# PSUM placement and PE ordering of the root-weight product (block 4) in phases 1 and 2, with the matching evacuation waits

A Trainium2 kernel in raw Bass, reviewed for correctness before it was run.

## The reference

~~~python
import numpy as np
import jax
import jax.numpy as jnp
def _softmax(x, axis=-1):
    return jax.nn.softmax(x, axis=axis)
def _gelu(x):
    return jax.nn.gelu(x, approximate=True)
def _silu(x):
    return jax.nn.silu(x)
def _sigmoid(x):
    return jax.nn.sigmoid(x)
def _layernorm(x, axis=-1, eps=1e-05):
    m = jnp.mean(x, axis=axis, keepdims=True)
    v = jnp.var(x, axis=axis, keepdims=True)
    return (x - m) / jnp.sqrt(v + eps)
def _scatter_add(tgt, idx, src, axis=0):
    return tgt.at[idx].add(src)
def _segment_sum(src, seg, n):
    return jax.ops.segment_sum(src, seg, n)
kernel_name = 'mk_gps_d1_gnn_r8_b07dec'
def setup_inputs(seed: int=0):
    np.random.seed(seed)
    _w = jnp.asarray
    def _rec_inputs():
        import jax
        import jax.numpy as jnp
        _gk = jax.random.key(seed)
        x = -0.0003713 + 1 * jax.random.normal(jax.random.fold_in(_gk, 1), (6250, 256), jnp.float32)
        _s = jax.random.randint(jax.random.fold_in(_gk, 2), (100000,), 0, 6250, jnp.int32)
        _d = jax.random.randint(jax.random.fold_in(_gk, 3), (100000,), 0, 6250, jnp.int32)
        _loop = jnp.arange(6250, dtype=jnp.int32)
        src = jnp.concatenate([_s, _d, _loop])
        dst = jnp.concatenate([_d, _s, _loop])
        _o = jnp.argsort(dst, stable=True)
        src = src[_o]
        dst = dst[_o]
        edge_type_8 = jax.random.randint(jax.random.fold_in(_gk, 12), (206250,), 0, 8, jnp.int32)
        return (x, src, dst, edge_type_8)
    x, src, dst, edge_type_8 = _rec_inputs()
    def _L0_gnn_setup():
        import jax, jax.numpy as jnp
        import numpy as np
        N_NODES = 6250
        N_EDGES = 37500
        N_REL = 8
        D = 256
        N_LAYERS = 3
        def _rgcn_layer(x, W, root, bias, src, dst, seg):
            agg = jax.ops.segment_sum(x[src], seg, num_segments=N_REL * N_NODES)
            agg = agg.reshape(N_REL, N_NODES, -1)
            return jnp.einsum('rnd,rde->ne', agg, W) + x @ root + bias
        key = jax.random.key(seed)
        k1, k2, k3, k4, k5 = jax.random.split(key, 5)
        x = jax.random.normal(k1, (N_NODES, D), dtype=jnp.float32)
        scale = 1.0 / np.sqrt(D)
        weights = jax.random.normal(k2, (N_LAYERS, N_REL, D, D), dtype=jnp.float32) * scale
        roots = jax.random.normal(k3, (N_LAYERS, D, D), dtype=jnp.float32) * scale
        biases = jnp.zeros((N_LAYERS, D), dtype=jnp.float32)
        edge_index = jax.random.randint(k4, (2, N_EDGES), 0, N_NODES, dtype=jnp.int64)
        edge_type = jax.random.randint(k5, (N_EDGES,), 0, N_REL, dtype=jnp.int64)
        return {'x': x, 'weights': weights, 'roots': roots, 'biases': biases, 'edge_index': edge_index, 'edge_type': edge_type}
    _L0_gnn_all = _L0_gnn_setup()
    _L0_gnn_in = {k: v for k, v in _L0_gnn_all.items() if k in ('weights', 'roots', 'biases')}
    del _L0_gnn_all
    def _L0_mix_setup():
        import jax, jax.numpy as jnp
        import numpy as np
        B, N, C = (8, 1024, 256)
        HEADS, DH, KR = (8, 32, 4)
        INNER = HEADS * DH
        FF = 4 * C
        EPS = 1e-05
        def layernorm(x, g, b):
            mu = jnp.mean(x, axis=-1, keepdims=True)
            var = jnp.mean((x - mu) ** 2, axis=-1, keepdims=True)
            return (x - mu) * jax.lax.rsqrt(var + EPS) * g + b
        key = jax.random.key(seed)
        ks = jax.random.split(key, 16)
        s = 0.02
        return {'x': jax.random.normal(ks[0], (B, N, C), jnp.float32), 'ln1_g': jnp.ones((C,), jnp.float32), 'ln1_b': jnp.zeros((C,), jnp.float32), 'Wx': jax.random.normal(ks[1], (C, INNER), jnp.float32) * s, 'bx': jnp.zeros((INNER,), jnp.float32), 'Wq': jax.random.normal(ks[2], (DH, KR), jnp.float32) * s, 'Wk': jax.random.normal(ks[3], (DH, KR), jnp.float32) * s, 'Wv': jax.random.normal(ks[4], (DH, DH), jnp.float32) * s, 'Wo': jax.random.normal(ks[5], (INNER, C), jnp.float32) * s, 'bo': jnp.zeros((C,), jnp.float32), 'ln2_g': jnp.ones((C,), jnp.float32), 'ln2_b': jnp.zeros((C,), jnp.float32), 'W1': jax.random.normal(ks[6], (C, FF), jnp.float32) * s, 'b1': jnp.zeros((FF,), jnp.float32), 'W2': jax.random.normal(ks[7], (FF, C), jnp.float32) * s, 'b2': jnp.zeros((C,), jnp.float32)}
    _L0_mix_all = _L0_mix_setup()
    _L0_mix_in = {k: v for k, v in _L0_mix_all.items() if k in ('ln1_g', 'ln1_b', 'Wx', 'bx', 'Wq', 'Wk', 'Wv', 'Wo', 'bo', 'ln2_g', 'ln2_b', 'W1', 'b1', 'W2', 'b2')}
    del _L0_mix_all
    def _L0_ffn_setup():
        import jax, jax.numpy as jnp
        import numpy as np
        NUM_EXPERTS = 8
        TOP_K = 2
        B, S, D = (8, 1024, 256)
        def _moe(tokens, router_w, w1, b1, w2, b2):
            N = tokens.shape[0]
            E = router_w.shape[0]
            logits = tokens.astype(jnp.float32) @ router_w.astype(jnp.float32).T
            probs = jax.nn.softmax(logits, axis=-1)
            rw, re = jax.lax.top_k(probs, TOP_K)
            if TOP_K > 1:
                rw = rw / jnp.maximum(rw.sum(-1, keepdims=True), 1e-12)
            rw = rw.astype(tokens.dtype)
            combine = jnp.zeros((N, E), tokens.dtype).at[jnp.arange(N)[:, None], re].set(rw)
            out = tokens
            for e in range(E):
                h = jax.nn.gelu(tokens @ w1[e] + b1[e], approximate=False)
                y = h @ w2[e] + b2[e]
                out = out + combine[:, e:e + 1] * y
            return out
        key = jax.random.key(seed)
        ks = jax.random.split(key, 4)
        scale = 1.0 / np.sqrt(D).astype(np.float32)
        return {'input_embeddings': jax.random.normal(ks[0], (B, S, D), jnp.float32), 'router_w': jax.random.normal(ks[1], (NUM_EXPERTS, D), jnp.float32) * scale, 'w1': jax.random.normal(ks[2], (NUM_EXPERTS, D, D), jnp.float32) * scale, 'b1': jnp.zeros((NUM_EXPERTS, D), jnp.float32), 'w2': jax.random.normal(ks[3], (NUM_EXPERTS, D, D), jnp.float32) * scale, 'b2': jnp.zeros((NUM_EXPERTS, D), jnp.float32)}
    _L0_ffn_all = _L0_ffn_setup()
    _L0_ffn_in = {k: v for k, v in _L0_ffn_all.items() if k in ('router_w', 'w1', 'b1', 'w2', 'b2')}
    del _L0_ffn_all
    return {'x': x, 'src': src, 'dst': dst, 'edge_type_8': edge_type_8, 'L0_gnn_weights': _L0_gnn_in['weights'], 'L0_gnn_roots': _L0_gnn_in['roots'], 'L0_gnn_biases': _L0_gnn_in['biases'], 'L0_mix_ln1_g': _L0_mix_in['ln1_g'], 'L0_mix_ln1_b': _L0_mix_in['ln1_b'], 'L0_mix_Wx': _L0_mix_in['Wx'], 'L0_mix_bx': _L0_mix_in['bx'], 'L0_mix_Wq': _L0_mix_in['Wq'], 'L0_mix_Wk': _L0_mix_in['Wk'], 'L0_mix_Wv': _L0_mix_in['Wv'], 'L0_mix_Wo': _L0_mix_in['Wo'], 'L0_mix_bo': _L0_mix_in['bo'], 'L0_mix_ln2_g': _L0_mix_in['ln2_g'], 'L0_mix_ln2_b': _L0_mix_in['ln2_b'], 'L0_mix_W1': _L0_mix_in['W1'], 'L0_mix_b1': _L0_mix_in['b1'], 'L0_mix_W2': _L0_mix_in['W2'], 'L0_mix_b2': _L0_mix_in['b2'], 'L0_ffn_router_w': _L0_ffn_in['router_w'], 'L0_ffn_w1': _L0_ffn_in['w1'], 'L0_ffn_b1': _L0_ffn_in['b1'], 'L0_ffn_w2': _L0_ffn_in['w2'], 'L0_ffn_b2': _L0_ffn_in['b2']}
def reference(x, src, dst, edge_type_8, L0_gnn_weights, L0_gnn_roots, L0_gnn_biases, L0_mix_ln1_g, L0_mix_ln1_b, L0_mix_Wx, L0_mix_bx, L0_mix_Wq, L0_mix_Wk, L0_mix_Wv, L0_mix_Wo, L0_mix_bo, L0_mix_ln2_g, L0_mix_ln2_b, L0_mix_W1, L0_mix_b1, L0_mix_W2, L0_mix_b2, L0_ffn_router_w, L0_ffn_w1, L0_ffn_b1, L0_ffn_w2, L0_ffn_b2):
    import jax
    import jax.numpy as jnp
    def _L0_gnn_ref(x, weights, roots, biases, edge_index, edge_type):
        import jax, jax.numpy as jnp
        import numpy as np
        N_NODES = 6250
        N_EDGES = 37500
        N_REL = 8
        D = 256
        N_LAYERS = 3
        def _rgcn_layer(x, W, root, bias, src, dst, seg):
            agg = jax.ops.segment_sum(x[src], seg, num_segments=N_REL * N_NODES)
            agg = agg.reshape(N_REL, N_NODES, -1)
            return jnp.einsum('rnd,rde->ne', agg, W) + x @ root + bias
        src, dst = (edge_index[0], edge_index[1])
        seg = edge_type * N_NODES + dst
        h = x
        for l in range(N_LAYERS - 1):
            h = jax.nn.relu(_rgcn_layer(h, weights[l], roots[l], biases[l], src, dst, seg))
        h = jax.nn.sigmoid(_rgcn_layer(h, weights[-1], roots[-1], biases[-1], src, dst, seg))
        return h
    def _L0_mix_ref(x, ln1_g, ln1_b, Wx, bx, Wq, Wk, Wv, Wo, bo, ln2_g, ln2_b, W1, b1, W2, b2):
        import jax, jax.numpy as jnp
        import numpy as np
        B, N, C = (8, 1024, 256)
        HEADS, DH, KR = (8, 32, 4)
        INNER = HEADS * DH
        FF = 4 * C
        EPS = 1e-05
        def layernorm(x, g, b):
            mu = jnp.mean(x, axis=-1, keepdims=True)
            var = jnp.mean((x - mu) ** 2, axis=-1, keepdims=True)
            return (x - mu) * jax.lax.rsqrt(var + EPS) * g + b
        b, n, c = x.shape
        h = layernorm(x, ln1_g, ln1_b)
        xm = h @ Wx + bx
        xm = xm.reshape(b, n, HEADS, DH).transpose(0, 2, 1, 3)
        q = jax.nn.softmax(xm @ Wq, axis=-1)
        k = jax.nn.softmax(xm @ Wk, axis=-2)
        v = xm @ Wv
        kv = jnp.einsum('bhnr,bhnd->bhrd', k, v)
        qkv = jnp.einsum('bhnr,bhrd->bhnd', q, kv)
        attn = qkv.transpose(0, 2, 1, 3).reshape(b, n, INNER) @ Wo + bo
        fx = attn + x
        h2 = layernorm(fx, ln2_g, ln2_b)
        m = jax.nn.gelu(h2 @ W1 + b1, approximate=False) @ W2 + b2
        return m + fx
    def _L0_ffn_ref(input_embeddings, router_w, w1, b1, w2, b2):
        import jax, jax.numpy as jnp
        import numpy as np
        NUM_EXPERTS = 8
        TOP_K = 2
        B, S, D = (8, 1024, 256)
        def _moe(tokens, router_w, w1, b1, w2, b2):
            N = tokens.shape[0]
            E = router_w.shape[0]
            logits = tokens.astype(jnp.float32) @ router_w.astype(jnp.float32).T
            probs = jax.nn.softmax(logits, axis=-1)
            rw, re = jax.lax.top_k(probs, TOP_K)
            if TOP_K > 1:
                rw = rw / jnp.maximum(rw.sum(-1, keepdims=True), 1e-12)
            rw = rw.astype(tokens.dtype)
            combine = jnp.zeros((N, E), tokens.dtype).at[jnp.arange(N)[:, None], re].set(rw)
            out = tokens
            for e in range(E):
                h = jax.nn.gelu(tokens @ w1[e] + b1[e], approximate=False)
                y = h @ w2[e] + b2[e]
                out = out + combine[:, e:e + 1] * y
            return out
        b, s, d = input_embeddings.shape
        tokens = input_embeddings.reshape(b * s, d)
        return _moe(tokens, router_w, w1, b1, w2, b2).reshape(b, s, d)
    edge_index = jnp.stack([src, dst])
    xn = _layernorm(x, axis=-1)
    x = x + _L0_gnn_ref(xn, L0_gnn_weights, L0_gnn_roots, L0_gnn_biases, edge_index, edge_type_8) + _L0_mix_ref(xn[None], L0_mix_ln1_g, L0_mix_ln1_b, L0_mix_Wx, L0_mix_bx, L0_mix_Wq, L0_mix_Wk, L0_mix_Wv, L0_mix_Wo, L0_mix_bo, L0_mix_ln2_g, L0_mix_ln2_b, L0_mix_W1, L0_mix_b1, L0_mix_W2, L0_mix_b2)[0]
    x = x + _L0_ffn_ref(_layernorm(x, axis=-1)[None], L0_ffn_router_w, L0_ffn_w1, L0_ffn_b1, L0_ffn_w2, L0_ffn_b2)[0]
    return x
_drawn_inputs = setup_inputs
def setup_inputs(seed=0):
    import zlib
    import numpy as np
    out = dict(_drawn_inputs(seed))
    spreads = {'L0_gnn_biases': (0.0, 0.763),
     'L0_mix_ln1_g': (1.0, 0.6),
     'L0_mix_ln1_b': (0.0, 0.8),
     'L0_mix_bx': (0.0, 0.8),
     'L0_mix_bo': (0.0, 0.567),
     'L0_mix_ln2_g': (1.0, 0.6),
     'L0_mix_ln2_b': (0.0, 2.0),
     'L0_mix_b1': (0.0, 1.262),
     'L0_mix_b2': (0.0, 0.527),
     'L0_ffn_b1': (0.0, 0.499),
     'L0_ffn_b2': (0.0, 0.335)}
    factors = {'L0_mix_Wx': 8.0, 'L0_mix_Wq': 8.0, 'L0_mix_Wk': 8.0, 'L0_mix_Wv': 8.0, 'L0_mix_Wo': 8.0}
    for name, (base, spread) in spreads.items():
        noise = np.random.default_rng([zlib.crc32(name.encode()), seed]).standard_normal(out[name].shape)
        drawn = base * np.exp(spread * noise) if base else spread * noise
        out[name] = jnp.asarray(drawn.astype(out[name].dtype))
    for name, factor in factors.items():
        out[name] = (out[name] * factor).astype(out[name].dtype)
    return out
~~~

## The kernel before

This version failed with a data race:

~~~text
PsumBankConflict: PSUM bank conflict (core 0): Activation READ(ps_a) and the earlier PE WRITE(ps_a) both use PSUM bank 5, partitions 0-31, and nothing orders them: the earlier instruction is PE instruction #3583 and engine Activation is only synchronized with PE instructions through #3581. Two engines may not access one 2048-byte PSUM bank within the same 32-partition quadrant at the same time, reads included and whether or not their bytes overlap (here partitions 0-124 on PE and 0-31 on Activation): the bank is one single-ported RAM per partition and the hardware does not arbitrate. On trn2 the NEFF runs to completion and NRT reports TRAINIUM_NC_ERROR_TYPE_PSUM_COLLISION (NRT_EXEC_COMPLETED_WITH_ERR, code 1004), a colliding read can return corrupted data and a colliding Activation or DVE write is mostly dropped; measured for every pairing of a PE write, an Activation read or write and a DVE read or write in one block, clean across quadrants and across banks. Order the two with a semaphore wait, or put them on different banks. (neuron-cc's scheduler fences such pairs, in a pass concourse does not run; Tile serializes the accesses to each PSUM bank.)
Prior Instruction I-79596 :  PE Matmult out=[dt.float32@ps_a_set+256:[[512, 125], [1, 256]]] in=[dt.float32@W_set+4352:[[4608, 128], [1, 256]], dt.float32@hT0_set+128:[[256, 128], [1, 125]]] start_tensor_calc=False stop_tensor_calc=True tile_size=(128, 128) tile_position=(0, 0)  update:S[y_done]++1
[cut]
~~~

Parts that the change does not touch are left out, as marked.

~~~python
import numpy as np
import concourse.bass as bass
from concourse import mybir
from concourse.alu_op_type import AluOpType as ALU
from contextlib import ExitStack
FP32 = mybir.dt.float32
I32 = mybir.dt.int32
U32 = mybir.dt.uint32
ACT = mybir.ActivationFunctionType
AX = mybir.AxisListType
EPS = 1e-5
WIN = 125
WIN_A = 112
TILE = 128
TILES = 4
RING = 8
STATIC = 7
FIRST = 3
HALF = 2
LN1 = 5
def gps_program(nc, t):
    nodes, D = t["x"].shape
    edges = t["src"].shape[0]
    R = t["L0_gnn_weights"].shape[1]
    ROWS = R + 1
    K = D // 128
    NW = nodes // WIN
    assert nodes % WIN == 0 and NW % 2 == 0 and NW % LN1 == 0
    body_edges = TILE * TILES * RING
    BODIES = -(-edges // body_edges)
    CHUNKS = BODIES * RING
    UNITS = CHUNKS
    FILLED = -(-edges // (TILE * TILES))
    LAST_CHUNKS = FILLED - (BODIES - 1) * RING
    NT = CHUNKS * TILES
    TB = -(-NT // 128)
# ... lines 37 to 40 left out
    H, DH = 8, 32
    KR = t["L0_mix_Wq"].shape[1]
    HK = H * KR
    FF = t["L0_mix_W1"].shape[1]
    FJ = FF // 128
    E = t["L0_ffn_w1"].shape[0]
    PADDED = 1 << 20
    QK = 4 * KR
    BDW = 2 * QK + 128
    table = [nc.dram_tensor(f"table{l}", [nodes * R, D], FP32).ap() for l in range(3)]
    table_nodes = [a.rearrange("(n r) d -> n (r d)", r=R) for a in table]
    base_dram = [nc.dram_tensor(f"base{l}", [nodes, D], FP32).ap() for l in (1, 2)]
    xn_dram = nc.dram_tensor("xn_scratch", [nodes, D], FP32).ap()
    res_dram = nc.dram_tensor("res_scratch", [nodes, D], FP32).ap()
    with ExitStack() as ctx:
        ctx.enter_context(nc.allow_non_contiguous_dma(reason="a few vectors go to a feature a partition"))
        def sb(name, shape, dt=FP32):
            return ctx.enter_context(nc.sbuf_tensor(name, shape, dt))
        def sem(name):
            return ctx.enter_context(nc.semaphore(name))
# ... lines 61 to 74 left out
        W = sb("W", [128, K, ROWS * D])
# ... lines 76 to 99 left out
        NV = 5 * K + FJ + 2 * E * K
# ... lines 101 to 109 left out
        VW = D + 1
# ... lines 111 to 130 left out
        GB = FJ // K
# ... lines 132 to 149 left out
        NB_INTS = NW + 3
        LAST, MORE, PASSES, FREES = 0, NW, 2 * NW, 2 * NW + 1
# ... lines 152 to 154 left out
        PREP = TB * 128
# ... lines 156 to 161 left out
        SP_ = max(n for n in range(1, 129) if edges % n == 0)
# ... lines 163 to 172 left out
        def ps(name, shape):
            return ctx.enter_context(nc.psum_tensor(name, shape, FP32))
        ps_out = [ps(f"ps_out{i}", [128, 512]) for i in range(2)]
        nodes_now = [ps_out[1 - i][:, D:D + WIN] for i in range(2)]
        nodes_next = [ps_out[1 - i][:, D + WIN:D + 2 * WIN] for i in range(2)]
        ps_tr = ps("ps_tr", [128, 512])
        ps_y = [ps(f"ps_y{i}", [128, 512]) for i in range(2)]
        ps_a = ps("ps_a", [128, 512])
        ps_b = ps("ps_b", [128, 512])
        ps_c = ps("ps_c", [128, 512])
        waits_apart = sem("waits_apart")
        consts_made = sem("consts_made")
# ... lines 185 to 216 left out
        y_evac_act = sem("y_evac_act")
        y_evac_dve = sem("y_evac_dve")
        table_stored = [sem(f"table_stored{i}") for i in range(2)]
        gathered = [[sem(f"gathered{s}_{h}") for h in range(TILES // HALF)] for s in range(RING)]
# ... lines 221 to 260 left out
        act_done = sem("act_done")
        down_done = sem("down_done")
        acc_done = sem("acc_done")
        out_stored = [sem(f"out_stored{i}") for i in range(2)]
        class Chain:
            def __init__(self, s, eng):
                self.s, self.eng, self.n = s, eng, 0
            def __call__(self, ins, base=0):
                self.n += 1
                ins.then_inc(self.s, 1)
                self.eng.wait_ge(self.s, base + self.n)
        EDGE_DMAS = (3 if full_blocks else 2) * 3 + 3
        N_MIX = 3 + 5 + 3 + 2 + 4 * 3 + 1
        def apart(eng):
            eng.sem_inc(waits_apart, 1)
        def stored_before(phase, turn, parity=0):
            whole = 32 if phase == 0 else 48
            earlier = (32 + 48 * (phase - 1)) * (NW // 2) if phase else 0
            return earlier + turn * whole + (4 * 16 * phase if parity else 0)
        S_CHAIN, P2_CHAIN, P3_CHAIN, R_CHAIN = 3, 15, 13, 9
        block = ctx.enter_context(nc.Block())
        def read_int(eng, at, top):
            ap = bounds[0:1, bass.ds(at, 1)] if not isinstance(at, int) else bounds[0:1, at:at + 1]
            return eng.value_load(ap, min_val=0, max_val=top)
        PREP_AT, ROWS_AT = 6, 7
        BOUNDS_AT = ROWS_AT + TB + 2
        LAST_TOP = (UNITS - 1) * NW
        MORE_TOP = 3 * NW * UNITS + 1
        def window(w):
            return (w, w % 2, w // 2)
        def products_before(phase, w):
            return w * 4 if phase == 0 else 4 * NW + ((phase - 1) * NW + w) * 5
        def dve_blocks_before(phase, w):
            return w if phase == 0 else NW + ((phase - 1) * NW + w) * 2
        def windows(eng, body, tail):
            last = None
            for w in range(NW):
                cur = window(w)
                body(cur, last)
                last = cur
            tail(last)
        ORDERS = [(1, 0, 2, 3)] + [(1, 0, 4, 2, 3)] * 2
        BANK = [(ps_y[0], ps_y[1], ps_b, ps_c)] + [(ps_y[0], ps_y[1], ps_y[0], ps_y[1], spare[:, D:2 * D])
                                                   for spare in (ps_tr, ps_a)]
        @block.sync
        def _(sp):
            for i in range(1, 4):
                sp.dma_start(x_bufs[i][:, :], t["x"][i * WIN:(i + 1) * WIN, :]).then_inc(x0_loaded[i], 16)
            sp.wait_ge(x0_loaded[3], 16)
            for b in range(4):
                sp.wait_ge(W0_loaded[b], 16 * K)
            sp.wait_ge(prep_zeroed, 1)
            for name, dst in (("src", prep_i), ("edge_type_8", prep_t), ("dst", prep_d)):
                a = t[name]
                v = dst[:, 0:TB * 128].rearrange("p (b f) -> p b f", f=128)
                if full_blocks:
                    sp.dma_start(v[:, 0:full_blocks, :], a[0:full_blocks * 128 * TILE]
                                 .rearrange("(b p f) -> p b f", p=128, f=TILE)).then_inc(edges_loaded, 16)
                sp.dma_start(v[0:last_rows, full_blocks, :],
                             a[full_blocks * 128 * TILE:full_tiles * TILE]
                             .rearrange("(p f) -> p f", f=TILE)).then_inc(edges_loaded, 16)
                sp.dma_start(v[last_rows:last_rows + 1, full_blocks, 0:rest],
                             a[full_tiles * TILE:edges].rearrange("(p f) -> p f", p=1)).then_inc(edges_loaded, 16)
            a = t["dst"]
            sp.dma_start(order_a[0:SP_, :], a.rearrange("(p f) -> p f", p=SP_)).then_inc(edges_loaded, 16)
            sp.dma_start(order_b[0:SP_ - 1, :], a[1:1 + (SP_ - 1) * ordC]
                         .rearrange("(p f) -> p f", p=SP_ - 1)).then_inc(edges_loaded, 16)
            sp.dma_start(order_b[SP_ - 1:SP_, 0:ordC - 1], a[1 + (SP_ - 1) * ordC:edges]
                         .rearrange("(p f) -> p f", p=1)).then_inc(edges_loaded, 16)
            for l in range(3):
                sp.dma_start(bias_bc[:, l, :], t["L0_gnn_biases"][l:l + 1, :].broadcast_to([WIN, D])
                              ).then_inc(gnn_bias_loaded, 16)
            sp.wait_ge(consts_made, 5)
            n_mix = 0
            def mix(dst, src):
                nonlocal n_mix
                n_mix += 1
                sp.dma_start(dst, src).then_inc(mix_loaded, 16)
            mix(root0, t["L0_gnn_roots"][0].rearrange("(k p) e -> p k e", p=128))
            mix(Wx[:, :, :], t["L0_mix_Wx"].rearrange("(k p) e -> p k e", p=128))
            mix(Wo[:, :, :], t["L0_mix_Wo"].rearrange("(k p) e -> p k e", p=128))
            for i, name in enumerate(("ln1_g", "ln1_b", "bx", "ln2_g", "ln2_b")):
                mix(vector_rows[i * K:(i + 1) * K, :], t["L0_mix_" + name].rearrange("(k p) -> k p", p=128))
            at = 5 * K + FJ
            mix(vector_rows[5 * K:at, :], t["L0_mix_b1"].rearrange("(j p) -> j p", p=128))
            mix(vector_rows[at:at + E * K, :], t["L0_ffn_b1"].rearrange("e (k p) -> (e k) p", p=128))
# ... lines 347 to 441 left out
        def _(act):
            def evac_y(phase, win, blocks):
                w, parity, turn = win
                T = w + phase * NW
                if 0 in blocks and not (phase == 0 and isinstance(w, int) and w < 2):
                    act.wait_ge(table_stored[parity], stored_before(phase, turn, parity))
                for b in blocks:
                    act.wait_ge(y_done, products_before(phase, w) + (ORDERS[phase].index(b) + 1))
                    nc.scalar.copy(y_stage[parity][:, b * 2 * D:(b + 1) * 2 * D],
                                   BANK[phase][b][0:WIN, 0:2 * D]).then_inc(y_evac_act, 1)
            def store_y(phase, win):
                w, parity, _ = win
                T = w + phase * NW
                act.wait_ge(y_evac_act, T * 3 + 3)
                act.wait_ge(y_evac_dve, dve_blocks_before(phase, w + 1))
                for p0, p1 in ((0, WIN_A), (WIN_A, WIN)):
                    act.dma_start(table_nodes[phase][bass.ds(w * WIN + p0, p1 - p0), :],
# ... lines 459 to 462 left out
            def evac_and_store(phase, win):
# ... lines 464 to 469 left out
                act.wait_ge(y_evac_act, (phase * NW + w) * 3 + 1)
                act.wait_ge(y_evac_dve, dve_blocks_before(phase, w) + 1)
                store(0, 4)
                if phase:
                    act.wait_ge(y_evac_dve, dve_blocks_before(phase, w) + 2)
                    act.dma_start(rows(base_dram[phase - 1], w), y_stage[parity][:, R * D:ROWS * D]
                                  ).then_inc(table_stored[parity], 16)
# ... lines 477 to 484 left out
            def copy_hT(phase, win, function=ACT.Copy):
                w, parity, _ = win
                act.wait_ge(tr_done, w + ((phase - 1) * NW + 1))
                nc.scalar.activation(hT[parity][:, :, :], ps_tr[:, 0:K * WIN].rearrange("p (k n) -> p k n", k=K),
                                     function).then_inc(hT_ready, 1)
            def rows(a, w):
# ... lines 491 to 529 left out
            def phase1(cur, prev):
# ... lines 531 to 542 left out
                for k in range(K):
                    last = nc.scalar.activation(xhatT[:, k, :], ps_a[:, k * WIN:(k + 1) * WIN], ACT.Identity,
                                                scale=cols[:, 0, k:k + 1], bias=cols[:, 1, k:k + 1])
                last.then_inc(xhatT_ready, 1)
                nc.scalar.copy(xnT[:, :, :], ps_a[:, K * WIN:2 * K * WIN].rearrange("p (k n) -> p k n", k=K)
                               ).then_inc(xnT_ready, 1)
                if prev:
# ... lines 550 to 555 left out
            def projections(w):
                act.wait_ge(xm_done, w + 1)
                for k in range(K):
                    last = nc.scalar.activation(xmT[:, k, :], ps_b[:, k * WIN:(k + 1) * WIN], ACT.Identity,
                                                scale=1.0, bias=cols[:, 2, k:k + 1])
                last.then_inc(xmT_ready, 1)
                act.wait_ge(qkv_done, w + 1)
                nc.scalar.copy(v_all[:, bass.ds(w, 1), 0:D].rearrange("p w (c d) -> p (w c) d", c=K),
                               ps_c[0:WIN, 0:K * BDW].rearrange("p (c d) -> p c d", c=K)[:, :, 2 * QK:BDW]
                               ).then_inc(v_copied, 1)
            def phase1_tail(win):
# ... lines 567 to 612 left out
            def take_q(w):
                act.wait_ge(qT_done, w + 1)
                nc.scalar.copy(qT[:, :], ps_a[0:HK, 0:WIN]).then_inc(qT_ready, 1)
            def xhat_transposed(win):
                act.wait_ge(mixT_done, win[0] + (NW + 1))
                for k in range(K):
                    last = nc.scalar.activation(xhatT[:, k, :], ps_a[:, k * WIN:(k + 1) * WIN], ACT.Identity,
                                                scale=cols[:, 3, k:k + 1], bias=cols[:, 4, k:k + 1])
                last.then_inc(xhatT_ready, 1)
            def gelus(win):
                w = win[0]
                for j in range(FJ):
                    if j % 4 == 0:
                        act.wait_ge(ff_done, w * 2 + (j // 4 + 1))
                    bank = (ps_b, ps_c)[j // 4]
                    nc.scalar.activation(gT[:, j, :], bank[:, (j % 4) * WIN:(j % 4 + 1) * WIN], ACT.Gelu,
                                         bias=b1_col[:, j:j + 1]).then_inc(gelu_done, 1)
# ... lines 630 to 671 left out
            def gelus3(win, experts_of):
                w = win[0]
                for e in experts_of:
# ... lines 675 to 681 left out
                    if e == 4:
                        act.wait_ge(combT_done, w + 1)
                        nc.scalar.copy(combT[:, :], ps_a[0:E, 256:256 + WIN]).then_inc(combT_ready, 1)
            def store_out(win):
                w, parity, _ = win
# ... lines 687 to 704 left out
        def _(dve):
            def evac_y(phase, win, block=None):
                w, parity, turn = win
                if block != 4:
                    if not (phase == 0 and w < 2):
                        dve.wait_ge(table_stored[parity], stored_before(phase, turn, parity))
                    dve.wait_ge(y_done, products_before(phase, w) + 1)
                    nc.vector.tensor_copy(y_stage[parity][:, 2 * D:4 * D], BANK[phase][1][0:WIN, 0:2 * D]).then_inc(y_evac_dve, 1)
                if phase and block != 1:
                    dve.wait_ge(y_done, products_before(phase, w) + 3)
                    nc.vector.tensor_tensor(y_stage[parity][:, R * D:ROWS * D], BANK[phase][4][0:WIN, 0:D],
                                            bias_bc[:, phase, :], ALU.add).then_inc(y_evac_dve, 1)
            def rsqrt(chain, done, var):
                v, bits, y, s = (newton[:, i:i + 1] for i in range(4))
# ... lines 719 to 857 left out
            def unit(l, w, i):
# ... lines 859 to 867 left out
                if k >= STATIC:
                    dve.wait_ge(onehot_used, k - (STATIC - 1))
                if i == FIRST or (i == 0 and w == 0):
                    dve.wait_ge(nodes_moved, l * NW + w + 1)
                ahead = i < FIRST and w > 0
# ... lines 873 to 929 left out
            def take_qk(w):
                dve.wait_ge(qkv_done, w + 1)
                dve.wait_ge(v_copied, w + 1)
                nc.vector.tensor_copy(qk_all[:, w * K:(w + 1) * K, :],
                                      ps_c[0:WIN, 0:K * BDW].rearrange("p (c d) -> p c d", c=K)[:, :, 0:2 * QK]
                                      ).then_inc(qk_copied, 1)
            def phase1_tail(win):
# ... lines 937 to 951 left out
            dve.wait_ge(mid_pe, 1)
            once(nc.vector.tensor_reduce(kmax[:, :], ps_a[0:HK, 0:WIN], axis=AX.X, op=ALU.max))
            nc.vector.tensor_scalar(kdiag[:, :], ident[0:HK, 0:HK], kmax[:, :], None, ALU.mult).then_inc(mid_ops, 1)
            dve.wait_ge(mid_pe, 2)
            kb = ps_b[0:WIN, 0:HK].rearrange("p (c j) -> p c j", c=K)
            for c in range(K):
                last = nc.vector.tensor_tensor(
# ... lines 959 to 967 left out
            dve.wait_ge(mid_pe, 3)
            once(nc.vector.reciprocal(kv_recip[:, :], ps_c[0:HK, D:VW]))
            once(nc.vector.tensor_scalar(kv_scaled[:, :], ps_c[0:HK, 0:D], kv_recip[:, :], None, ALU.mult))
            nc.vector.tensor_tensor(kv[:, :], kv_scaled[:, :], head_mask[:, :], ALU.mult).then_inc(mid_ops, 1)
            dve.wait_ge(mid_pe, 4)
            nc.vector.tensor_copy(kvT[:, :, :], ps_a[:, 0:K * HK].rearrange("p (k j) -> p k j", k=K)).then_inc(mid_ops, 1)
            dve.wait_ge(mid_pe, 5)
            nc.vector.tensor_copy(kvWo[:, :], ps_b[0:HK, 0:D]).then_inc(mid_ops, 1)
            def phase2(cur, prev, step):
                w, parity, turn = cur
# ... lines 978 to 984 left out
            def attended(cur):
# ... lines 986 to 991 left out
                dve.wait_ge(attn_done, w + 1)
                chain(nc.vector.tensor_tensor(fx[:, :], ps_a[0:WIN, 0:D], fx[:, :], ALU.add), done)
                chain(nc.vector.bn_stats(stats[:, :], fx[:, :]), done)
                apart(dve)
# ... lines 996 to 1003 left out
            def residual(win):
# ... lines 1005 to 1007 left out
                dve.wait_ge(ffo_done, w + 1)
                nc.vector.tensor_tensor(res_win[:, :], ps_tr[0:WIN, D:2 * D], r0[parity][:, :], ALU.add).then_inc(res_ready, 1)
            def phase2_tail(win):
                evac_y(2, win)
# ... lines 1012 to 1035 left out
            def largest_logit(win):
                dve.wait_ge(logits_done, win[0] + 1)
                nc.vector.tensor_reduce(small[:, 0:1], ps_a[0:WIN, 0:E], axis=AX.X, op=ALU.max,
                                        negate=True).then_inc(lmax_ready, 1)
            def router(win):
# ... lines 1041 to 1061 left out
            def take(win, experts):
                w, parity, turn = win
                for e in experts:
                    if e % 2 == 0:
                        dve.wait_ge(down_done, w * E + (e + 2))
                    nc.vector.scalar_tensor_tensor(
                        out=acc[parity][:, :], in0=(ps_b, ps_c)[e // 2 % 2][0:WIN, e % 2 * D:(e % 2 + 1) * D],
                        scalar=combine[:, e:e + 1], in1=acc[parity][:, :],
                        op0=ALU.mult, op1=ALU.add).then_inc(acc_done, 1)
                    dve.wait_ge(acc_done, w * E + (e + 1))
            def take_b2(win):
                w, parity, _ = win
                dve.wait_ge(b2_done, w + 1)
                nc.vector.tensor_tensor(acc[parity][:, :], acc[parity][:, :], ps_a[0:WIN, 0:D],
                                        ALU.add).then_inc(b2_taken, 1)
                dve.wait_ge(b2_taken, w + 1)
# ... lines 1078 to 1092 left out
                router(win)
                sums(win)
            def sums(win):
                take(win, range(0, 4))
                take_b2(win)
                take(win, range(4, E))
            def phase3_tail(win):
                assert layer_out(win) == P3_CHAIN
                take(window(win[0] - 1), range(4, E))
                whole_block(win)
            layer(2, phase3, phase3_tail)
        @block.tensor
        def _(pe):
            pe.sem_inc(slots_free, RING)
            for h in range(2):
                pe.sem_inc(more_used[h], 1)
            pe.wait_ge(consts_made, 5)
            def transposed_rows(b):
                if b == 0:
                    pe.wait_ge(prep_ready, 1)
                else:
                    pe.wait_ge(prep_ev, 2 * b)
                for src, half in ((prep_f, 0), (prep_df, 1)):
                    nc.tensor.transpose(ps_out[half][:, 0:128], src[:, b * 128:(b + 1) * 128],
                                        ident[:, :]).then_inc(prep_tr, 1)
            def vectors_transposed():
                pe.wait_ge(mix_loaded, 16 * N_MIX)
                pe.wait_ge(prep_ev, 2 * TB)
                nc.tensor.transpose(ps_out[0][:, 0:NV], vector_rows[:, :], ident[0:NV, 0:NV]).then_inc(prep_tr, 1)
            def firsts_to_blocks():
                pe.wait_ge(prep_ev, 2 * TB)
                firsts = targets[0:1, 0:NT].rearrange("p (c j) -> p c j", j=TILES)[:, :, 0]
                nc.tensor.matmul(ps_a[0:NW, 0:UNITS], ones_row[0:1, 0:NW], firsts, start=True,
                                 stop=True).then_inc(firsts_spread, 1)
            def bounds_transposed():
                pe.wait_ge(prep_chain, 5)
                nc.tensor.matmul(ps_a[0:1, 0:NW], bounds_f[:, 0:1], ident[0:NW, 0:NW], start=True, stop=True)
                nc.tensor.matmul(ps_a[0:1, NW:NW + 1], order_cnt[:, 0:1], ones_col[:, :], start=True,
                                 stop=True).then_inc(bounds_tr, 1)
            def transform(phase, win, src):
                T = win[0] + phase * NW
                pe.wait_ge(hT_ready, T)
                for k in range(K):
                    last = nc.tensor.transpose(ps_tr[:, k * WIN:(k + 1) * WIN], src[:, k * 128:(k + 1) * 128],
                                               ident[0:WIN, 0:WIN])
                last.then_inc(tr_done, 1)
            def products(phase, win, blocks=None):
                w, parity, _ = win
                T = w + phase * NW
                pe.wait_ge(hT_ready, T + 1)
                for b in blocks or ORDERS[phase]:
                    if phase == 0 and b == 1 and w:
                        pe.wait_ge(y_evac_dve, w)
                    if phase == 0 and b != 1 and w:
                        pe.wait_ge(y_evac_act, (w - 1) * 3 + (0, 2, 3).index(b) + 1)
                    if phase and b == 1:
                        pe.wait_ge(y_evac_act, T * 3)
                        pe.wait_ge(y_evac_dve, dve_blocks_before(phase, w))
                    if phase and b == 2:
                        pe.wait_ge(y_evac_act, T * 3 + 1)
                    if phase and b == 3:
                        pe.wait_ge(y_evac_dve, dve_blocks_before(phase, w) + 1)
                    if phase == 0 and w == 0:
                        pe.wait_ge(W0_loaded[b], 16 * K)
                    n = 2 * D if b < 4 else D
                    for k in range(K):
                        last = nc.tensor.matmul(BANK[phase][b][0:WIN, 0:n], hT[parity][:, k, :],
                                                W[:, k, b * 2 * D:b * 2 * D + n], start=(k == 0), stop=(k == K - 1))
                    last.then_inc(y_done, 1)
            def phase0(cur, prev):
                w = cur[0]
                if ROWS_AT <= w < ROWS_AT + TB:
                    transposed_rows(w - ROWS_AT)
                if w == ROWS_AT + TB:
                    vectors_transposed()
                if w == BOUNDS_AT:
                    firsts_to_blocks()
                if w == BOUNDS_AT + 2:
                    bounds_transposed()
                products(0, cur)
            windows(pe, phase0, lambda win: None)
            start = pe.alloc_register("start_pe")
            done = pe.alloc_register("done_pe")
            pe.reg_mov(done, 1)
            passes = pe.snap(read_int(pe, PASSES, NW))
            landed = None
            def whole_number(reg, top):
                return pe.snap(reg, min_val=0, max_val=top)
            def add_tile(w, lhsT, slot, j, first=False, last=False):
                return nc.tensor.matmul(ps_out[w % 2][0:WIN, 0:D], lhsT,
                                        ring[:, bass.ds(slot + j * D, D)], start=first, stop=last)
            def unit(l, w, i):
                last = i == STATIC - 1
                if last:
                    pe.reg_mov(start, read_int(pe, LAST + w, LAST_TOP))
                k = (l * NW + w) * STATIC + i
                pos = pe.snap(whole_number(start, LAST_TOP) + (0 if last else i))
                slot = pe.snap((pos % RING) * (TILES * D))
                if i == 0 and l * NW + w >= 2:
                    pe.wait_ge(summed, l * NW + w - 1)
                pe.wait_ge(onehot_ready, k + (FIRST if i == 0 else 1))
                for j in range(TILES):
                    if j % HALF == 0:
                        pe.wait_ge(halves_ready, pos * (TILES // HALF) + landed + j // HALF)
# ... lines 1197 to 1218 left out
            def layer(l, body, tail, done=0):
                if not done:
                    layer_begun(l)
                for w in range(NW):
                    body(window(w), window(w - 1) if w else None,
                         lambda i: unit(l, w, i) if w or i >= done else None)
                tail(window(NW - 1))
            def output_transposed(phase, win):
# ... lines 1227 to 1230 left out
            def phase1(cur, prev, unit):
# ... lines 1232 to 1238 left out
                for k in range(K):
                    last = nc.tensor.transpose(ps_a[:, k * WIN:(k + 1) * WIN], xhat[:, k * 128:(k + 1) * 128],
                                               ident[0:WIN, 0:WIN])
                for k in range(K):
                    last = nc.tensor.transpose(ps_a[:, (K + k) * WIN:(K + k + 1) * WIN],
                                               xn_in[cur[1]][:, k * 128:(k + 1) * 128], ident[0:WIN, 0:WIN])
                last.then_inc(mixT_done, 1)
                unit(5)
                if prev:
                    products(1, prev, (1, 0, 4))
                if w < NW - 1:
                    mixed(w)
# ... lines 1251 to 1256 left out
                if w == NW - 1:
                    products(1, prev, (2, 3))
                unit(6)
                if prev and w < NW - 1:
                    products(1, prev, (2, 3))
            def mixed(w):
                pe.wait_ge(xhatT_ready, w + 1)
                for m in range(K):
                    for k in range(K):
                        last = nc.tensor.matmul(ps_b[:, m * WIN:(m + 1) * WIN], Wx[:, k, m * 128:(m + 1) * 128],
                                                xhatT[:, k, :], start=(k == 0), stop=(k == K - 1))
                last.then_inc(xm_done, 1)
            def queries_keys_values(w):
# ... lines 1270 to 1272 left out
                for c in range(K):
                    last = nc.tensor.matmul(ps_c[0:WIN, c * BDW:(c + 1) * BDW], xmT[:, c, :], Wqkv[:, :],
                                            start=True, stop=True)
                last.then_inc(qkv_done, 1)
            def phase1_tail(win):
                output_transposed(1, win)
                products(1, win)
                mixed(win[0])
                queries_keys_values(win[0])
            layer(0, phase1, phase1_tail)
            pe.wait_ge(mid_ops, 1)
            nc.tensor.transpose(ps_a[0:HK, 0:WIN], kmax_part[:, :], ident[0:WIN, 0:WIN]).then_inc(mid_pe, 1)
            pe.wait_ge(mid_ops, 2)
            nc.tensor.matmul(ps_b[0:WIN, 0:HK], ones_row[:, :], kdiag[:, :], start=True, stop=True).then_inc(mid_pe, 1)
            pe.wait_ge(mid_act, 2)
            layer_begun(1)
            for w in range(NW):
                if w == NW // 2:
                    unit(1, 0, 0)
                    unit(1, 0, 1)
                last = nc.tensor.matmul(ps_c[0:HK, 0:VW], kexp[:, w, :], v_all[:, w, :],
                                        start=(w == 0), stop=(w == NW - 1))
            last.then_inc(mid_pe, 1)
            unit(1, 0, 2)
            pe.wait_ge(mid_ops, 3)
            for k in range(K):
                last = nc.tensor.transpose(ps_a[:, k * HK:(k + 1) * HK], kv[:, k * 128:(k + 1) * 128],
                                           ident[0:HK, 0:HK])
            last.then_inc(mid_pe, 1)
            pe.wait_ge(mid_ops, 4)
            for k in range(K):
                last = nc.tensor.matmul(ps_b[0:HK, 0:D], kvT[:, k, :], Wo[:, k, :], start=(k == 0), stop=(k == K - 1))
            last.then_inc(mid_pe, 1)
            pe.wait_ge(mid_ops, 5)
            pe.wait_ge(W_loaded, 16 * (2 * K + 2))
            def xhat_transposed(win):
                pe.wait_ge(xhat_ready, win[0] + (NW + 1))
                for k in range(K):
                    last = nc.tensor.transpose(ps_a[:, k * WIN:(k + 1) * WIN], xhat[:, k * 128:(k + 1) * 128],
                                               ident[0:WIN, 0:WIN])
                last.then_inc(mixT_done, 1)
            def up_projection(win, half):
                if win[0] == 0 and half == 0:
                    pe.wait_ge(ff_loaded, 32)
                pe.wait_ge(xhatT_ready, win[0] + (NW + 1))
                bank = (ps_b, ps_c)[half]
                for j in range(4 * half, 4 * half + 4):
                    for k in range(K):
                        last = nc.tensor.matmul(bank[:, (j % 4) * WIN:(j % 4 + 1) * WIN],
                                                W1[:, k, j * 128:(j + 1) * 128], xhatT[:, k, :],
                                                start=(k == 0), stop=(k == K - 1))
                last.then_inc(ff_done, 1)
            def down_projection(win):
                w = win[0]
                if w:
                    pe.wait_ge(res_ready, w)
                for j in range(FJ):
                    pe.wait_ge(gelu_done, w * FJ + (j + 1))
                    last = nc.tensor.matmul(ps_tr[0:WIN, D:2 * D], gT[:, j, :], W2[:, j, :],
                                            start=(j == 0), stop=(j == FJ - 1))
                last.then_inc(ffo_done, 1)
            def phase2(cur, prev, unit):
                w = cur[0]
                unit(0)
                if prev:
                    xhat_transposed(prev)
                unit(1)
                unit(2)
                if prev and w < NW - 1:
                    up_projection(prev, 0)
                unit(3)
                if prev:
                    output_transposed(2, prev)
                if prev and w < NW - 1:
                    up_projection(prev, 1)
                unit(4)
                if w < NW - 1:
                    query_transposed(w)
                unit(5)
                if prev:
                    products(2, prev, (1, 0, 4))
                if w < NW - 1:
                    attention(w)
                more_units(1, w)
                if prev and w < NW - 1:
                    down_projection(prev)
                if w == NW - 1:
                    products(2, prev, (2, 3))
                unit(6)
                if prev and w < NW - 1:
                    products(2, prev, (2, 3))
            def query_transposed(w):
                pe.wait_ge(q_ready, w + 1)
                nc.tensor.transpose(ps_a[0:HK, 0:WIN], q_cur[:, :], ident[0:WIN, 0:WIN]).then_inc(qT_done, 1)
            def attention(w):
                pe.wait_ge(qT_ready, w + 1)
                nc.tensor.matmul(ps_a[0:WIN, 0:D], qT[:, :], kvWo[:, :], start=True, stop=True).then_inc(attn_done, 1)
            def phase2_tail(win):
                prev = window(win[0] - 1)
                output_transposed(2, win)
                products(2, win)
                query_transposed(win[0])
                up_projection(prev, 0)
                up_projection(prev, 1)
                attention(win[0])
                down_projection(prev)
                xhat_transposed(win)
                up_projection(win, 0)
                up_projection(win, 1)
                down_projection(win)
            layer(1, phase2, phase2_tail, FIRST)
            def tokens_transposed(win):
                if win[0] == 0:
                    pe.wait_ge(moe_loaded, 16 * 2 * E)
                    pe.wait_ge(y_evac_act, 3 * 3 * NW)
                    pe.wait_ge(y_evac_dve, dve_blocks_before(3, 0))
                    pe.wait_ge(res_ready, NW)
                pe.wait_ge(t_ready, win[0] + 1)
                transform(3, win, xhat)
            def experts(win, part):
                w, parity, _ = win
                def logits():
                    pe.wait_ge(hT_ready, w + (3 * NW + 1))
                    for k in range(K):
                        last = nc.tensor.matmul(ps_a[0:WIN, 0:E], hT[parity][:, k, :], rwT[:, k, :],
                                                start=(k == 0), stop=(k == K - 1))
                    last.then_inc(logits_done, 1)
                def up(e):
                    if e >= 2:
                        pe.wait_ge(act_done, w * E + (e - 1))
                    for f in range(K):
                        for k in range(K):
                            last = nc.tensor.matmul(ps_y[e % 2][:, f * WIN:(f + 1) * WIN],
                                                    w1e[:, e, k, f * 128:(f + 1) * 128], hT[parity][:, k, :],
                                                    start=(k == 0), stop=(k == K - 1))
                    last.then_inc(up_done, 1)
                def down(e):
# ... lines 1410 to 1412 left out
                    for f in range(K):
                        last = nc.tensor.matmul((ps_b, ps_c)[e // 2 % 2][0:WIN, e % 2 * D:(e % 2 + 1) * D],
                                                gT[:, (e % GB) * K + f, :],
                                                w2e[:, e, f, :], start=(f == 0), stop=(f == K - 1))
                    last.then_inc(down_done, 1)
                def weights_transposed():
                    pe.wait_ge(comb_ready, w + 1)
                    nc.tensor.transpose(ps_a[0:E, 256:256 + WIN], combine[:, :],
                                        ident[0:WIN, 0:WIN]).then_inc(combT_done, 1)
                def biases():
                    pe.wait_ge(combT_ready, w + 1)
                    nc.tensor.matmul(ps_a[0:WIN, 0:D], combT[:, :], b2e[:, :], start=True,
                                     stop=True).then_inc(b2_done, 1)
                if part == 0:
# ... lines 1427 to 1453 left out
            PARTS_BEHIND = {3: (0,), 4: (1, 2), 5: (3, 4), 6: (5,)}
# ... lines 1455 to 1470 left out
_OUT = "out_0_dram"
def kernel(**inputs):
# ... lines 1473 to 1476 left out
    for name, value in inputs.items():
        a = np.ascontiguousarray(value)
        arrays[f"in_{name}_dram"] = a
        t[name] = nc.dram_tensor(f"in_{name}_dram", a.shape, mybir.dt.from_np(a.dtype), kind="ExternalInput").ap()
    t["out"] = nc.dram_tensor(_OUT, arrays["in_x_dram"].shape, FP32, kind="ExternalOutput").ap()
# ... lines 1482 to 1485 left out
~~~

## The change

The change removes the bank clash on `ps_a` between the root product of phase 2 and the Activation copy of the transposed queries. Phase 2's fifth block moves from the spare half of `ps_a` into `ps_y[1]`, after block 1 has been evacuated, and block 3 then waits for block 4's evacuation. The phase 2 body issues block 4 after attention and the extra units, so that PE does not wait on VectorE too early. Transposes into `ps_tr` also wait for VectorE to finish reading phase 1's fifth block from that bank.

~~~diff
--- before.py
+++ after.py
@@ -299,10 +299,10 @@
                 body(cur, last)
                 last = cur
             tail(last)
         ORDERS = [(1, 0, 2, 3)] + [(1, 0, 4, 2, 3)] * 2
-        BANK = [(ps_y[0], ps_y[1], ps_b, ps_c)] + [(ps_y[0], ps_y[1], ps_y[0], ps_y[1], spare[:, D:2 * D])
-                                                   for spare in (ps_tr, ps_a)]
+        BANK = [(ps_y[0], ps_y[1], ps_b, ps_c)] + [(ps_y[0], ps_y[1], ps_y[0], ps_y[1], fifth)
+                                                   for fifth in (ps_tr[:, D:2 * D], ps_y[1])]
         @block.sync
         def _(sp):
             for i in range(1, 4):
                 sp.dma_start(x_bufs[i][:, :], t["x"][i * WIN:(i + 1) * WIN, :]).then_inc(x0_loaded[i], 16)
@@ -1131,8 +1131,10 @@
                                  stop=True).then_inc(bounds_tr, 1)
             def transform(phase, win, src):
                 T = win[0] + phase * NW
                 pe.wait_ge(hT_ready, T)
+                if phase == 1 or phase == 2 and win[0] == 0:
+                    pe.wait_ge(y_evac_dve, dve_blocks_before(phase, win[0]))
                 for k in range(K):
                     last = nc.tensor.transpose(ps_tr[:, k * WIN:(k + 1) * WIN], src[:, k * 128:(k + 1) * 128],
                                                ident[0:WIN, 0:WIN])
                 last.then_inc(tr_done, 1)
@@ -1149,10 +1151,12 @@
                         pe.wait_ge(y_evac_act, T * 3)
                         pe.wait_ge(y_evac_dve, dve_blocks_before(phase, w))
                     if phase and b == 2:
                         pe.wait_ge(y_evac_act, T * 3 + 1)
+                    if phase == 2 and b == 4:
+                        pe.wait_ge(y_evac_dve, dve_blocks_before(phase, w) + 1)
                     if phase and b == 3:
-                        pe.wait_ge(y_evac_dve, dve_blocks_before(phase, w) + 1)
+                        pe.wait_ge(y_evac_dve, dve_blocks_before(phase, w) + phase)
                     if phase == 0 and w == 0:
                         pe.wait_ge(W0_loaded[b], 16 * K)
                     n = 2 * D if b < 4 else D
                     for k in range(K):
@@ -1349,12 +1353,14 @@
                 if w < NW - 1:
                     query_transposed(w)
                 unit(5)
                 if prev:
-                    products(2, prev, (1, 0, 4))
+                    products(2, prev, (1, 0))
                 if w < NW - 1:
                     attention(w)
                 more_units(1, w)
+                if prev:
+                    products(2, prev, (4,))
                 if prev and w < NW - 1:
                     down_projection(prev)
                 if w == NW - 1:
                     products(2, prev, (2, 3))
~~~

## The check

The check is the build for the chip, then a run in the instruction-level simulator with its race detector on. The run must end, and the outputs must be finite and agree with the reference within bounds. The ways it can end:

A. it passes
B. a data race: two accesses to the same memory (SBUF, PSUM or DRAM) that nothing orders, a PSUM bank conflict among them
C. a semaphore race: a wait that different increments can meet, or an increment or clear that is not ordered with a wait and can change what the wait sees
D. deadlock or hang: instructions wait on each other for ever, whether the build finds the cycle, the simulator stops, or the run times out
E. NaN or inf turns up in an output or on the way
F. wrong values: finite, but they differ from the reference by more than the check allows
G. a read of memory that was never written or still holds another tile's data, or an access out of bounds
H. the build refuses the kernel: no space, an operand or instruction that the hardware rules do not allow, or a check of the builder such as low-precision accumulation
I. the chip stops the program with an error

## The review, before the run

**The old fault.** In phase 2, `BANK[2][4]` was `ps_a[:, D:2*D]`. PE wrote it while ScalarE's `take_q` read `ps_a[0:HK, 0:WIN]`. The PSUM page of the Trainium skill says disjoint columns of one bank and quadrant still collide. With `fifth = ps_y[1]`, the phase 2 uses of `ps_a` are:
- `query_transposed`, then `take_q`, then `attention` behind `qT_ready`.
- `attended` on VectorE, behind `attn_done`.
- `xhat_transposed`, behind `xhat_ready`, which should follow the `attended` read.
- The next `query_transposed`, after `up_projection` has waited `xhatT_ready`.

In the last body that `up_projection` is skipped. The tail's `products(2, win)` waits `y_evac_act >= T*3` before `query_transposed`, which covers the ScalarE read if that read precedes the evacuations.

**`ps_y[1]` in phase 2.** The order is b1, b0, b4, b2, b3, and b1, b4 and b3 share the bank.
- b1 waits `y_evac_act >= T*3` (previous b3 read) and all earlier VectorE evacuations.
- b4 waits `dve_blocks_before + 1`, so block 1 has been read.
- b3 waits `dve_blocks_before + phase`, which is +2 here, so block 4 has been read. In phase 1 it stays +1, which is right because block 4 is in `ps_tr` there.
- Each window adds two to `y_evac_dve`, matching `NW + ((phase-1)*NW + w)*2`.

**`ps_y[0]`.** b2 waits `T*3 + 1`, so b0 has been read. This is unchanged.

**`y_done` numbering.** The split `(1, 0)`, `(4,)`, `(2, 3)` keeps the `ORDERS` sequence, so b4 is still the third increment. VectorE's `+ 3` and ScalarE's indices still hold. With w = NW-1 the sequence is the same, and the tail issues all five in order.

**`ps_tr`.** Phase 1's block 4 is read by VectorE from columns 256 to 511, and the next transposes write columns 0 to 249 of the same bank. The new wait orders them: NW + 2w for phase 1, and 3·NW for phase 2 window 0. The old run reached phase 2 with no conflict reported, so this order was probably implied already and the wait should not block. For phase 2 with w > 0, the VectorE reader is `residual`. `transform` has no visible `res_ready` wait, so the order rests on the hidden `output_transposed` wait and VectorE program order.

**Deadlock.** This is the least trusted place. In the phase 2 body PE now needs block 1 evacuated after `more_units(1, w)` and before `down_projection(prev)`. VectorE's order there is not shown.
- If VectorE runs `residual(prev)` before `evac_y(2, prev)`, it waits `ffo_done`, which PE gives only after b4. That is a cycle.
- If `evac_y` runs whole before VectorE feeds the extra units, it waits for the third `y_done` while PE waits in `more_units`. That is also a cycle.
- The order attended, extra units, evacuation, residual is free of both, and the exact slot chosen for b4 fits it. Old b3 already waited for block 1's evacuation at a point after `more_units`.

On ScalarE, the old report says Activation was synchronized through #3581. That is two PE instructions before the final b4 matmul, so it is b0's last. ScalarE therefore evacuates b0 before `take_q` and does not wait for block 4 first, so `attention` before b4 does not trap it.

In the tail VectorE starts with `evac_y(2, win)`. PE's b1, b0, b4 chain alternates with it without a cycle.

**Other checks.**
- `hT[parity]` is read later by b4, but b2 and b3 already read it later still.
- The `y_stage` waits are untouched.
- `tokens_transposed` waits 9·NW and 5·NW evacuations before phase 3 reuses `ps_y`.
- Slices are `[0:125, 0:256]` in a 512-column bank. `start` on k = 0 opens a bank with no other open group.
- Arithmetic is unchanged. No new unwritten reads or operand forms appear.
- `y_evac_dve` is incremented by VectorE alone in the code shown.

Chances: A 64%, B 14%, C 2%, D 14%, E 1%, F 3%, G 1%, H 1%, I 0%.

Forecast: A

## The result

The version passed the check. It also gave the right result on a Trainium2 chip.

## Why

The failing read can be placed from the old report. The PE write was the k = 1 matmul of block 4: `W_set+4352` is 2304 + 4·512. The Activation read covered partitions 0-31 of `ps_a`. With HK = 32, that fits `take_q`, which reads `ps_a[0:HK, 0:WIN]`. Activation was synchronized only through #3581, which is block 0's last matmul.

**`ps_a`.** `BANK[2][4]` is now `ps_y[1]`, so no block of `products` shares the bank with `take_q` in phase 2. Issuing block 4 after `attention(w)` alone would have ordered it behind `take_q` through `qT_ready`. It would still have left a PE write in `ps_a`, the bank of the attention result (not run). The bank change takes that write out of `ps_a`.

**`ps_y[1]`.** Blocks 1, 4 and 3 now take turns in it.
- NW is 50, so phase 2 begins with 50 + 100 = 150 VectorE evacuations.
- For window w, block 1 waits for 150 + 2w and for `T * 3` ScalarE evacuations, so the previous block 3 has been read.
- Block 4 waits for 151 + 2w, so block 1 has been read.
- Block 3 waits for `dve_blocks_before(phase, w) + phase`, which is 152 + 2w, so block 4 has been read.

Had the last threshold stayed at `+ 1`, PE could have overwritten block 4 while VectorE still read it (not run). In phase 1 the same expression gives `+ 1`, which is right there, since block 4 sits in `ps_tr`.

**Event numbers.** The calls `(1, 0)`, `(4,)`, `(2, 3)` keep the order in `ORDERS`. Block 4 is therefore still the third `y_done` of its window, as VectorE's `products_before(phase, w) + 3` needs. In the last trip blocks 2 and 3 are issued before `unit(6)`, as in the old code, and still follow block 4, and the tail issues all five in order.

**Deadlock.** In PE code order, `attention(w)` and `more_units(1, w)` now come first. The block 4 wait on block 1's evacuation follows, and then `down_projection(prev)`. VectorE's `attended` waits for `attn_done`, which PE now gives before that wait. With block 4 left in `products(2, prev, (1, 0, 4))`, PE would have waited for VectorE ahead of `attention`. If VectorE reaches `attended` before evacuating block 1, neither could go on (not run; VectorE's order is not shown). The run ended, so the new position fits the order that VectorE has.

**`hT[parity]`.** Block 4 reads it later than before, but blocks 2 and 3 already read it later still. The next `copy_hT` into that buffer waits on a `tr_done` that PE issues after those products.

**`ps_tr`.** The wait added in `transform` orders the transposes after VectorE's read of phase 1's fifth block, at 50 + 2w evacuations, and at 150 for the first window of phase 2. The order was probably implied already: the old run got to phase 2 without a report there. No run leaves out the new thresholds or the move of block 4 one at a time, so how each would fail is read from the code.

## On a chip

The simulator pass leaves open the timing on silicon: the PSUM page of the Trainium skill says the chip does not arbitrate bank collisions, and that colliding reads near the edge of the overlap can return wrong data without an error. Here the version also gave the right result on a Trainium2 chip.

## The review in hindsight

The forecast was right. The step that decided it was the turn-by-turn trace of `ps_y[1]`: "b3 waits `dve_blocks_before + phase`, which is +2 here, so block 4 has been read." Together with the check that the split calls keep block 4 as the third `y_done`, it settled the turns in `ps_y[1]` and the numbering with values; parts of the `ps_a` and `ps_tr` order still rested on lines left out.

The deadlock part was also sound. It placed PE's new wait between `more_units(1, w)` and `down_projection(prev)` and named two VectorE orders that would close a cycle. It then used the old report's #3581 to show that ScalarE evacuates block 0 before `take_q` without waiting for block 4. VectorE's phase 2 body is left out above, so the remaining doubt about D could not be closed by reading, and the 14% was fair.

## What to carry to other kernels

When a product moves to another PSUM bank to end a conflict, list every user of the new bank in issue order, and check that each later write into that bank, even to other columns, waits for a count that includes the last read by another engine. When one more block shares the bank, the next block must also wait for that block's reader; here the same semaphore counts that read, so the threshold rose by one. The added wait also binds PE at its place in program order, so check that nothing the other engine needs before that count is issued after the wait. If a group of calls is split, confirm that shared event numbers keep their sequence.
